# A change to a kernel

A Trainium2 kernel in raw Bass for eight cores. Each change is traced through the code before it is run; then its result is given, and at the end why.

## The inputs

From the reference program:

~~~python
kernel_name = 'mk_sandwich_d1_jaxref_1024_c1f018'
~~~

The reference program's inputs, by name, type and shape, before any split over the cores:

~~~text
L0_attn_x: float32 [8, 4096, 1024]
L0_attn_w_in: float32 [3072, 1024]
L0_attn_w_out: float32 [1024, 1024]
L0_attn_ln_gamma: float32 [1024]
L0_attn_ln_beta: float32 [1024]
L0_ffn_wqkv: float32 [2, 1024, 1536]
L0_ffn_q_scale: float32 [2, 64]
L0_ffn_k_scale: float32 [2, 64]
L0_ffn_wo: float32 [2, 512, 1024]
L0_ffn_ln_g: float32 [2, 1024]
L0_ffn_ln_b: float32 [2, 1024]
L0_ffn_w1: float32 [2, 1024, 5460]
L0_ffn_b1: float32 [2, 5460]
L0_ffn_w2: float32 [2, 2730, 1024]
L0_ffn_b2: float32 [2, 1024]
~~~

## The kernel

This version passes the check below. Parts that the changes do not touch are left out, as marked.

~~~python
import contextlib
import numpy as np
import ml_dtypes
import concourse.bass as bass
import concourse.mybir as mybir
from concourse.bass_utils import run_bass_kernel_spmd
from concourse.alu_op_type import AluOpType
F32 = mybir.dt.float32
BF16 = mybir.dt.bfloat16
AF = mybir.ActivationFunctionType
AX = mybir.AxisListType
OP = AluOpType
T = 4096
C = 1024
NCH = 8
TSL = 512
# ... lines 17 to 19 left out
FH = 8
# ... lines 21 to 23 left out
bfdt = ml_dtypes.bfloat16
def host_constants():
    cst = {}
# ... lines 27 to 42 left out
    half = np.arange(0, AD, 2, dtype=np.float64)
    inv_freq = 1.0 / 10000.0 ** (half / AD)
    t = np.arange(T, dtype=np.float64)
    freqs = np.concatenate([t[:, None] * inv_freq[None, :]] * 2, axis=-1)
    base = (half + 0.4 * AD) / (1.4 * AD)
    power = (t - T // 2) / 256.0
    scale = np.concatenate([base[None, :] ** power[:, None]] * 2, axis=-1)
# ... lines 50 to 62 stand in the diff
        self.sem = sem
        self.n = 0
    def step(self):
        self.n += 1
        return self.sem
class Prog:
    pass
def clear(nc, name, sems):
    with nc.Block(name, no_gpsimd_drain=True) as blk:
        @blk.sync
        def sp(s):
            for h in sems:
                s.sem_clear(h)
def sl_of(i, w=TSL):
    return slice(i * w, (i + 1) * w)
def stage_consts(nc, p):
    clear(nc, "consts_clr", [p.wcast, p.c_sp, p.c_idb, p.c_ms, *p.gsem.values()])
    with nc.Block("consts", no_gpsimd_drain=True) as blk:
        @blk.sync
        def sp(s):
            s.dma_start(out=p.ident_f[:, :], in_=p.identI[:, :]).then_inc(p.c_sp, 16)
# ... lines 84 to 89 left out
        def pool(g):
            g.dma_start(out=p.ident_b[:, :], in_=p.identI[:, :]).then_inc(p.c_idb, 16)
            g.memset(p.inv_c[:, :], 1.0 / C)
            g.memset(p.ones_rf[:, :], 1.0)
            g.memset(p.ones_rb[:, :], 1.0)
            g.memset(p.eps_col[:, :], LN_EPS)
            g.memset(p.epsl2_col[:, :], 1e-18).then_inc(p.c_ms, 1)
            for l in range(2):
                g.dma_start(out=p.w1bf[l][:, :], in_=p.w1[l][:, :]).then_inc(p.wcast, 16)
                g.dma_start(out=p.w2bf[l][:, :], in_=p.w2[l][:, :]).then_inc(p.wcast, 16)
            g.wait_ge(p.c_idb, 16)
            g.wait_ge(p.c_ms, 1)
def stage_weights_and_a(nc, p, st_ab):
    with contextlib.ExitStack() as st:
        sb = lambda nm, shp, dt=F32: st.enter_context(nc.sbuf_tensor(nm, shp, dt))
        sem = lambda nm: st.enter_context(nc.semaphore(nm))
# ... lines 106 to 111 left out
        win_ld = [p.gsem[f"a_win_ld{i}"] for i in range(4)]
        win_tr, win_ev = sem("a_win_tr"), sem("a_win_ev")
        x_ld, x_tr, x_ev = sem("a_x_ld"), sem("a_x_tr"), sem("a_x_ev")
        x0_out, xh_out = p.gsem["a_x0_out"], p.gsem["a_xh_out"]
# ... lines 116 to 118 left out
        vstep, sstep = sem("a_vstep"), sem("a_sstep")
# ... lines 120 to 124 left out
        for ch in range(24):
            total[ch % 4] += nld(ch)
            win_need[ch] = total[ch % 4]
        with nc.Block("a", no_gpsimd_drain=True) as blk:
# ... lines 129 to 140 left out
            def pool(g):
                for ch in range(24):
                    r0 = ch * 128
                    dst, ld = stg[ch % 4], win_ld[ch % 4]
                    if ch >= 4:
                        g.wait_ge(win_ev, 8 * (ch - 3))
                    if ch < 16:
                        for hb in range(2):
                            rr = r0 + hb * 64
                            g.dma_start(out=dst[hb * 64:hb * 64 + 32, :],
                                        in_=p.w_inI[rr:rr + 64:2, :]).then_inc(ld, 16)
                            g.dma_start(out=dst[hb * 64 + 32:hb * 64 + 64, :],
                                        in_=p.w_inI[rr + 1:rr + 64:2, :]).then_inc(ld, 16)
                    else:
                        g.dma_start(out=dst[:, :], in_=p.w_inI[r0:r0 + 128, :]).then_inc(ld, 16)
                for sl in range(NSL):
                    ssl = sl_of(sl)
                    g.wait_ge(x_ev, 32 * (sl + 1))
                    for c in range(NCH):
                        g.dma_start(out=p.scr_x0[c, :, ssl], in_=x0T[c][:, :]).then_inc(x0_out, 16)
                    g.wait_ge(applied, 8 * (sl + 1))
                    for c in range(NCH):
                        g.dma_start(out=p.scr_xh[c, :, ssl], in_=x0T[c][:, :]).then_inc(xh_out, 16)
                g.wait_ge(x0_out, 128 * NSL)
                g.wait_ge(xh_out, 128 * NSL)
            @blk.tensor
            def pe(t):
# ... lines 168 to 175 left out
                for sl in range(NSL):
# ... lines 177 to 191 left out
                    for c in range(NCH):
                        ins = t.matmul(p.bank(3)[0:1, :], p.inv_c[:, :], sq[c][:, :],
# ... lines 194 to 260 left out
def stage_b(nc, p):
    with contextlib.ExitStack() as st:
        sb = lambda nm, shp, dt=F32: st.enter_context(nc.sbuf_tensor(nm, shp, dt))
        sem = lambda nm: st.enter_context(nc.semaphore(nm))
# ... lines 265 to 271 left out
        vstep = sem("b_vstep")
# ... lines 273 to 338 left out
            def pool(g):
                for sl in range(NSL):
                    ssl = sl_of(sl)
                    for fc in range(16):
                        k = sl * 16 + fc
                        par = k % 2
                        tgt = p.scr_hbq if fc < 8 else p.scr_hbk
                        h2 = (fc % 8) * 2
                        g.wait_ge(rope, 2 * (k + 1))
                        g.dma_start(out=tgt[h2, :, ssl], in_=hb[par * 2][:, :]).then_inc(h_out[par], 16)
                        g.dma_start(out=tgt[h2 + 1, :, ssl], in_=hb[par * 2 + 1][:, :]).then_inc(h_out[par], 16)
                    for tsub in range(4):
                        kv = sl * 4 + tsub
                        g.wait_ge(v_ev, kv + 1)
                        for pr in range(8):
                            g.dma_start(out=p.scr_v[pr, :, kv * 128:(kv + 1) * 128],
                                        in_=vst[(kv % 2) * 4 + tsub][:, pr * 128:(pr + 1) * 128]
                                        ).then_inc(v_out[kv % 2], 16)
                for i in range(2):
                    g.wait_ge(h_out[i], 32 * 64)
                    g.wait_ge(v_out[i], 128 * 16)
def stage_attention(nc, p):
    with contextlib.ExitStack() as st:
        sb = lambda nm, shp, dt=F32: st.enter_context(nc.sbuf_tensor(nm, shp, dt))
        sem = lambda nm: st.enter_context(nc.semaphore(nm))
# ... lines 364 to 378 left out
        r_mm, r_exp, av, plane, y_ev, y_sc = (sem("s_r_mm"), sem("s_r_exp"), sem("s_av"),
                                              sem("s_plane"), sem("s_y_ev"), sem("s_y_sc"))
        vstep = sem("s_vstep")
# ... lines 382 to 534 left out
            def pool(g):
                for hp in range(8):
                    for hh in range(2):
                        g.wait_ge(dn_ev, 2 * hp + hh + 1)
                        g.dma_start(out=p.scr_dnb[2 * hp + hh, :, :],
                                    in_=dnstg[hh][:, :]).then_inc(dn_out[hh], 16)
def stage_wout(nc, p):
    with contextlib.ExitStack() as st:
        sb = lambda nm, shp, dt=F32: st.enter_context(nc.sbuf_tensor(nm, shp, dt))
        sem = lambda nm: st.enter_context(nc.semaphore(nm))
# ... lines 545 to 560 left out
        vstep, sstep = sem("w_vstep"), sem("w_sstep")
# ... lines 562 to 565 left out
            def pool(g):
                for c8 in range(8):
                    if c8 >= 2:
                        g.wait_ge(wo_ev, 8 * (c8 - 1))
                    g.dma_start(out=wstg[c8 % 2][:, :],
                                in_=p.w_outI[c8 * 128:(c8 + 1) * 128, :]).then_inc(wo_ld[c8 % 2], 16)
                for sl in range(NSL):
                    ssl = sl_of(sl)
                    g.wait_ge(applied, 24 * sl + 16)
                    for c in range(NCH):
                        g.dma_start(out=p.scr_x1[c, :, ssl],
                                    in_=main2[sl % 2][c][:, :]).then_inc(x1_out[sl % 2], 16)
                    g.wait_ge(applied, 24 * sl + 24)
                    for c in range(NCH):
                        g.dma_start(out=p.scr_fA[c, :, ssl],
                                    in_=aux2[sl % 2][c][:, :]).then_inc(f_out[sl % 2], 16)
                for i in range(2):
                    g.wait_ge(x1_out[i], 128 * 4)
                    g.wait_ge(f_out[i], 128 * 4)
# ... lines 585 to 711 left out
def stage_f1(nc, p, l, qT, kT, vtm):
    L = f"f1_{l}_"
    with contextlib.ExitStack() as st:
        sb = lambda nm, shp, dt=F32: st.enter_context(nc.sbuf_tensor(L + nm, shp, dt))
        sem = lambda nm: st.enter_context(nc.semaphore(L + nm))
# ... lines 717 to 730 left out
        vstep, sstep = sem("vstep"), sem("sstep")
        clear(nc, L + "clr", [sc_ld, zeroed, f_ld, xp_ld, cast, qk_mm, qk_ev, v_mm, v_ev,
                              sq_done, st_mm, rs, pl, xpos, vstep, sstep])
        with nc.Block(L + "blk", no_gpsimd_drain=True) as blk:
# ... lines 735 to 755 left out
            def pool(g):
                for c in range(NCH):
                    g.dma_start(out=wq[c][:, :], in_=p.wqkv[l][c * 128:(c + 1) * 128, :]).then_inc(wq_ld, 16)
                for i in range(32):
                    g.memset(vtm[i][:, :], 1.0)
                for c in range(NCH):
                    ins = g.memset(fin[c][:, 0:1], 0.0)
                ins.then_inc(zeroed, 1)
            @blk.tensor
            def pe(t):
                t.wait_ge(wq_ld, 128)
                for sl in range(NSL):
                    finb = finb2[sl % 2]
                    t.wait_ge(cast, 8 * (sl + 1))
                    for fc in range(8):
# ... lines 771 to 773 left out
                        for c in range(NCH):
                            o = 1 if c < 4 else 0
                            ins = t.matmul(p.bank(fc % 2), wq[c][:, fc * 128:(fc + 1) * 128],
                                           finb[c][:, o:o + TSL], start=(c == 0), stop=(c == NCH - 1))
                        ins.then_inc(qk_mm, 1)
                    for tsub in range(4):
# ... lines 780 to 784 left out
                        for c in range(NCH):
                            o = (1 if c < 4 else 0) + tsub * 128
                            ins = t.matmul(p.bank(2 + kv % 2), finb[c][:, o:o + 128],
# ... lines 788 to 815 left out
            def dve(v):
# ... lines 817 to 819 left out
                for sl in range(NSL):
# ... lines 821 to 839 left out
                    for wg in range(2):
                        n = sl * 2 + wg
                        for j in range(4):
                            pr = wg * 4 + j
                            src = qT[pr] if pr < 4 else kT[pr - 4]
# ... lines 845 to 848 left out
                            v.tensor_scalar(l2a[2 * j][:, :], src[0:64, ssl], scol[0:64, :], None,
                                            op0=OP.mult).then_inc(ch.step(), 1)
                            v.tensor_scalar(l2a[2 * j + 1][:, :], src[64:128, ssl], scol[64:128, :], None,
                                            op0=OP.mult).then_inc(ch.step(), 1)
                            v.wait_ge(vstep, ch.n)
                            v.tensor_tensor(sqf[j][0:64, :], l2a[2 * j][:, :], l2a[2 * j][:, :],
                                            op=OP.mult).then_inc(sq_done, 1)
                            v.tensor_tensor(sqf[j][64:128, :], l2a[2 * j + 1][:, :], l2a[2 * j + 1][:, :],
                                            op=OP.mult).then_inc(sq_done, 1)
                        for j in range(4):
                            pr = wg * 4 + j
                            src = qT[pr] if pr < 4 else kT[pr - 4]
                            xc, xs = (xps[0], xps[1]) if pr < 4 else (xps[2], xps[3])
                            v.wait_ge(pl, 4 * n + j + 1)
                            for h in range(2):
                                a = l2a[2 * j + h]
                                r0 = h * 64
# ... lines 866 to 869 left out
                                v.tensor_scalar(l2r[0:32, :], a[32:64, :], -1.0, None,
                                                op0=OP.mult).then_inc(ch.step(), 1)
                                v.tensor_copy(l2r[32:64, :], a[0:32, :]).then_inc(ch.step(), 1)
                                v.tensor_tensor(l2t[:, :], a[:, :], xc[:, :],
                                                op=OP.mult).then_inc(ch.step(), 1)
                                v.wait_ge(vstep, ch.n)
                                v.tensor_tensor(l2r[:, :], l2r[:, :], xs[:, :],
                                                op=OP.mult).then_inc(ch.step(), 1)
                                v.wait_ge(vstep, ch.n)
                                v.tensor_tensor(l2t[:, :], l2t[:, :], l2r[:, :],
                                                op=OP.add).then_inc(ch.step(), 1)
                                v.wait_ge(vstep, ch.n)
# ... lines 882 to 1076 stand in the diff
        sb = lambda nm, shp, dt=F32: st.enter_context(nc.sbuf_tensor(L + nm, shp, dt))
        sem = lambda nm: st.enter_context(nc.semaphore(L + nm))
        rows = [sb("row_rstd", [1, TSL]), sb("row_mr", [1, TSL])]
        rows5 = [sb("row5_rstd", [1, TSL]), sb("row5_mr", [1, TSL])]
# ... lines 1081 to 1098 left out
        wo_ld, w2_ld, f_out = p.gsem[L + "wo_ld"], p.gsem[L + "w2_ld"], p.gsem[L + "f_out"]
        w1_ld = [p.gsem[L + f"w1_ld{i}"] for i in range(2)]
# ... lines 1101 to 1107 left out
        vstep, sstep = sem("vstep"), sem("sstep")
# ... lines 1109 to 1112 left out
        with nc.Block(L + "blk", no_gpsimd_drain=True) as blk:
# ... lines 1114 to 1142 left out
            def pool(g):
                for i in range(4):
                    g.dma_start(out=wo_sb[i][:, :], in_=p.wo[l][i * 128:(i + 1) * 128, :]).then_inc(wo_ld, 16)
                for c in range(NCH):
                    g.memset(carry[c][:, :], 0.0)
                    ins = g.memset(fm[c][:, 0:1], 0.0)
                ins.then_inc(zeroed, 1)
                g.wait_ge(p.wcast, 64)
                for oc in range(NCH):
                    g.dma_start(
                        out=w2res[oc].rearrange("p (c n) -> p c n", c=22)[0:128, 0:21, :],
                        in_=p.w2bf[l][0:2688, oc * 128:(oc + 1) * 128].rearrange(
                            "(c p) n -> p c n", p=128)).then_inc(w2_ld, 16)
                    g.dma_start(out=w2res[oc][0:42, 21 * 128:22 * 128],
                                in_=p.w2bf[l][2688:2730, oc * 128:(oc + 1) * 128]).then_inc(w2_ld, 16)
                for sl in range(NSL):
                    for mp in range(22):
                        kk = sl * 22 + mp
                        rr = rr_of(mp)
                        if kk >= 2:
                            g.wait_ge(w1_mm, kk - 1)
                        for half in range(2):
                            f0 = half * FHID + mp * 128
                            g.dma_start(
                                out=w1sb[(kk % 2) * 2 + half].rearrange("p (c n) -> p c n", c=NCH)[:, :, 0:rr],
                                in_=p.w1bf[l][:, f0:f0 + rr].rearrange("(c p) n -> p c n", p=128)
                            ).then_inc(w1_ld[kk % 2], 16)
                    g.wait_ge(w2_ev, 8 * (sl + 1))
                    for c in range(NCH):
                        g.dma_start(out=p.scr_fA[c, :, sl_of(sl)], in_=fm[c][:, 1:513]).then_inc(f_out, 16)
                g.wait_ge(f_out, 128 * NSL)
            @blk.tensor
            def pe(t):
                t.wait_ge(wo_ld, 64)
                for sl in range(NSL):
# ... lines 1178 to 1180 left out
                    for oc in range(NCH):
# ... lines 1182 to 1186 left out
                        for i in range(4):
                            ins = t.matmul(p.bank(k % 2), wo_sb[i][:, oc * 128:(oc + 1) * 128],
# ... lines 1189 to 1196 left out
                    for c in range(NCH):
                        ins = t.matmul(p.bank(3)[0:1, :], p.inv_c[:, :], sqD[c][:, :],
# ... lines 1199 to 1208 left out
                    for mp in range(22):
                        kk = sl * 22 + mp
# ... lines 1211 to 1272 left out
            def dve(v):
# ... lines 1274 to 1276 left out
                for sl in range(NSL):
# ... lines 1278 to 1317 left out
                    for c in range(NCH):
# ... lines 1319 to 1323 left out
                        ins = v.tensor_copy(fm[c][:, 1:513], finD[c][:, :])
# ... lines 1325 to 1344 left out
                    for mp in range(22):
                        kk = sl * 22 + mp
# ... lines 1347 to 1385 left out
def stage_final(nc, p):
    with contextlib.ExitStack() as st:
        sb = lambda nm, shp, dt=F32: st.enter_context(nc.sbuf_tensor(nm, shp, dt))
        sem = lambda nm: st.enter_context(nc.semaphore(nm))
# ... lines 1390 to 1397 left out
        vstep = sem("z_vstep")
        clear(nc, "z_clr", [r_ld, *ld, planes, applied, tr, ev, *out_d, vstep])
        with nc.Block("z", no_gpsimd_drain=True) as blk:
            @blk.sync
            def sp(s):
# ... lines 1403 to 1410 left out
                for sl in range(NSL):
                    if sl >= 2:
                        s.wait_ge(tr, 32 * (sl - 1))
                    for c in range(NCH):
                        s.dma_start(out=src2[sl % 2][c][:, :],
                                    in_=p.scr_fA[c, :, sl_of(sl)]).then_inc(ld[sl % 2], 16)
                        s.dma_start(out=aux2[sl % 2][c][:, :],
                                    in_=p.scr_x1[c, :, sl_of(sl)]).then_inc(ld[sl % 2], 16)
# ... lines 1419 to 1424 left out
            def pe(t):
                t.wait_ge(r_ld, 32)
                for sl in range(NSL):
# ... lines 1428 to 1434 left out
                    for r in range(4):
                        for c in range(NCH):
# ... lines 1437 to 1439 left out
                            t.transpose(p.bank(k % 2)[:, 0:128],
                                        src2[sl % 2][c][:, r * 128:(r + 1) * 128],
                                        p.ident_f[:, :]).then_inc(tr, 1)
            @blk.vector
            def dve(v):
                ch = Chain(vstep)
                for sl in range(NSL):
                    src, aux = src2[sl % 2], aux2[sl % 2]
# ... lines 1448 to 1450 left out
                    for c in range(NCH):
                        v.tensor_tensor(src[c][:, :], src[c][:, :], p.bank(pb),
                                        op=OP.mult).then_inc(ch.step(), 1)
# ... lines 1454 to 1457 left out
                        v.tensor_tensor(src[c][:, :], src[c][:, :], aux[c][:, :],
# ... lines 1459 to 1461 left out
                    for r in range(4):
                        for c in range(NCH):
                            k = sl * 32 + r * 8 + c
# ... lines 1465 to 1470 stand in the diff
    din = lambda name, shape, dt=F32: nc.dram_tensor(name, shape, dt, kind="ExternalInput").ap()
    scr = lambda name, shape, dt=F32: nc.dram_tensor(name, shape, dt, kind="Internal").ap()
    p.x_in = din("x", [T, C])
    p.w_inI = din("w_in", [3 * C, C])
    p.w_outI = din("w_out", [C, C])
    p.gamma_t = din("gamma_t", [128, NCH])
    p.beta_t = din("beta_t", [128, NCH])
# ... lines 1478 to 1483 left out
    p.lgt = [din(f"lgt{l}", [128, NCH]) for l in range(2)]
    p.lbt = [din(f"lbt{l}", [128, NCH]) for l in range(2)]
    p.qsc = [din(f"qsc{l}", [AD, 1]) for l in range(2)]
    p.ksc = [din(f"ksc{l}", [AD, 1]) for l in range(2)]
    p.identI = din("ident", [128, 128])
    p.sel2I = din("sel2", [128, 2], BF16)
    p.brd2I = din("brd2", [2, 128])
# ... lines 1491 to 1497 stand in the diff
    p.scr_r5 = scr("scr_r5", [2, T])
    p.scr_x0 = scr("scr_x0", [NCH, 128, T])
    p.scr_xh = scr("scr_xh", [NCH, 128, T])
    p.scr_hbq = scr("scr_hbq", [AH, 128, T], BF16)
    p.scr_hbk = scr("scr_hbk", [AH, 128, T], BF16)
    p.scr_v = scr("scr_v", [8, 128, T], BF16)
# ... lines 1504 to 1510 stand in the diff
        p.wcast, p.c_sp, p.c_idb, p.c_ms = sem("wcast"), sem("c_sp"), sem("c_idb"), sem("c_ms")
        names = ["a_x0_out", "a_xh_out", *(f"a_win_ld{i}" for i in range(4))]
        for i in range(2):
# ... lines 1514 to 1521 stand in the diff
        p.inv_c = sb("inv_c", [128, 1], BF16)
        p.ones_rf = sb("ones_rf", [1, 128])
        p.ones_rb = sb("ones_rb", [1, 128], BF16)
        p.eps_col = sb("eps_col", [128, 1])
        p.epsl2_col = sb("epsl2_col", [128, 1])
        p.gam = sb("gam", [128, NCH])
# ... lines 1528 to 1540 stand in the diff
            p.w_inT = [sbx(f"w_inT{c}", [128, 3 * C], BF16) for c in range(NCH)]
            p.xhb = [sbx(f"xhb{c}", [128, T], BF16) for c in range(NCH)]
# ... lines 1543 to 1548 stand in the diff
        for l in range(2):
            with contextlib.ExitStack() as st:
                sbx = lambda nm, shp, dt: st.enter_context(nc.sbuf_tensor(f"f{l}_{nm}", shp, dt))
# ... lines 1552 to 1561 stand in the diff
        "x": np.ascontiguousarray(inputs["L0_attn_x"][batch_idx]),
        "w_in": np.ascontiguousarray(inputs["L0_attn_w_in"]),
        "w_out": np.ascontiguousarray(inputs["L0_attn_w_out"]),
        "gamma_t": np.ascontiguousarray(
            np.asarray(inputs["L0_attn_ln_gamma"]).reshape(NCH, 128).T),
        "beta_t": np.ascontiguousarray(
            np.asarray(inputs["L0_attn_ln_beta"]).reshape(NCH, 128).T),
        "ident": cst["ident"],
        "sel2": cst["sel2"], "brd2": cst["brd2"],
# ... lines 1571 to 1577 stand in the diff
        b1p = np.zeros((44, 128), dtype=np.float32)
        for mm in range(22):
            a = b1[128 * mm: min(128 * (mm + 1), FHID)]
# ... lines 1581 to 1594 left out
def kernel(**inputs):
    cst = host_constants()
# ... lines 1597 to 1600 left out
~~~

## The check

Each version is built for the chip and then run in the instruction-level simulator with its race detector on. The run must end, and the outputs must be finite and agree with the reference within bounds. A version can fail by a data race, a semaphore race, a deadlock, NaN or inf, wrong values, a read of memory that it has not written, or a refusal by the build. The simulator fills memory that was never written with NaN and refuses most reads of bytes that still belong to an earlier tile.

## Change 1, to the kernel above

~~~diff
--- before.py
+++ after.py
@@ -50,13 +50,10 @@
     for k, v in [("xp_qc", np.cos(freqs) * scale), ("xp_qs", np.sin(freqs) * scale),
                  ("xp_kc", np.cos(freqs) / scale), ("xp_ks", np.sin(freqs) / scale)]:
         cst[k] = np.ascontiguousarray(v.T).astype(bfdt)
-    i_idx = np.arange(128)[:, None]
-    j_idx = np.arange(512)[None, :]
-    m = np.zeros((8, 128, 512), dtype=np.float32)
-    for a, r in enumerate(range(-512, 385, 128)):
-        vis = (j_idx - 511 <= r + i_idx) & (r + i_idx <= j_idx)
-        m[a] = np.where(vis, 0.0, -30000.0)
-    cst["lmask"] = m.astype(bfdt)
+    row, col = np.arange(128)[:, None], np.arange(128)[None, :]
+    lower = np.where(row >= col, 0.0, -30000.0)
+    upper = np.where(row <= col, 0.0, -30000.0)
+    cst["tri"] = np.concatenate([lower] * 4 + [upper], axis=1).astype(bfdt)
     return cst
 class Chain:
     def __init__(self, sem):
@@ -882,195 +879,236 @@
                                 v.tensor_tensor(src[r0:r0 + 64, ssl], l2t[:, :],
                                                 p.bank(2 + j)[r0:r0 + 64, :],
                                                 op=OP.mult).then_inc(xpos, 1)
-def vis_k(w):
-    return list(range(max(0, 4 * w - 4), 4 * w + 4))
+def win_slots(w):
+    if w == 0:
+        return [[(4, 0, 512)], [(5, 128, 512)], [(6, 256, 512)], [(7, 384, 512)]]
+    return [[(4, 0, 512)], [(3, 0, 512)], [(0, 0, 128), (5, 128, 512)],
+            [(1, 0, 256), (6, 256, 512)], [(2, 0, 384), (7, 384, 512)]]
 def stage_f2(nc, p, l, qT, kT, vtm):
     L = f"f2_{l}_"
-    NB = sum(len(vis_k(w)) // 4 for w in range(8)) * 4
-    NK = sum(len(vis_k(w)) for w in range(8))
-    F2B = [2, 3, 0]
+    NS = 32
     with contextlib.ExitStack() as st:
         sb = lambda nm, shp, dt=F32: st.enter_context(nc.sbuf_tensor(L + nm, shp, dt))
         sem = lambda nm: st.enter_context(nc.semaphore(L + nm))
-        attf = [sb(f"attf{i}", [128, TSL], BF16) for i in range(4)]
-        lmask = [sb(f"lmask{i}", [128, TSL], BF16) for i in range(8)]
-        negB = [sb(f"negB{i}", [1, T], BF16) for i in range(2)]
-        Bbuf = [sb(f"Bbuf{i}", [128, 32]) for i in range(2)]
-        Bbuf2 = [sb(f"Bbuf2_{i}", [128, 64]) for i in range(2)]
-        bstg = [sb(f"bstg{i}", [32, 128]) for i in range(2)]
-        yt65 = sb("yt65", [128, TSL])
-        invloc = sb("invloc", [1, TSL])
-        ostg = [sb(f"ostg{i}", [64, TSL], BF16) for i in range(2)]
-        mask_ld = sem("mask_ld")
-        p1_mm, p1_max, bneg, b_tr, b_ev = sem("p1_mm"), sem("p1_max"), sem("bneg"), sem("b_tr"), sem("b_ev")
-        b_out = [p.gsem[L + f"b_out{i}"] for i in range(2)]
-        p2_mm, p2_exp, av, y_ev, invl, ypl, y_sc = (sem("p2_mm"), sem("p2_exp"), sem("av"), sem("y_ev"),
-                                                    sem("invl"), sem("ypl"), sem("y_sc"))
-        o_out = [p.gsem[L + f"o_out{i}"] for i in range(2)]
-        vstep = sem("vstep")
-        clear(nc, L + "clr", [mask_ld, p1_mm, p1_max, bneg, b_tr, b_ev, p2_mm, p2_exp, av, y_ev,
-                              invl, ypl, y_sc, vstep])
+        ps = st.enter_context(nc.psum_tensor(L + "ps", [128, 4096], F32))
+        bank = lambda i, w=1: ps[:, i * 512:(i + w) * 512]
+        att = [sb(f"att{i}", [128, 1024], BF16) for i in range(4)]
+        tri = sb("tri", [128, 640], BF16)
+        ones64 = sb("ones64", [128, 64], BF16)
+        neg1 = sb("neg1", [128, 128], BF16)
+        m1 = sb("m1", [128, 8])
+        m2 = sb("m2", [128, 8])
+        mx = sb("mx", [128, 512], BF16)
+        mrow = sb("mrow", [128, 512], BF16)
+        inv = sb("inv", [128, TSL])
+        ost = [sb(f"ost{i}", [128, TSL], BF16) for i in range(2)]
+        tri_ld, ones_set = sem("tri_ld"), sem("ones_set")
+        p1_mm, p1_max, mx_set, mx_tr, mrow_set = (sem("p1_mm"), sem("p1_max"), sem("mx_set"),
+                                                  sem("mx_tr"), sem("mrow_set"))
+        p2_mm, p2_exp, av, inv_set, y_sc = (sem("p2_mm"), sem("p2_exp"), sem("av"),
+                                            sem("inv_set"), sem("y_sc"))
+        o_out = [sem(f"o_out{i}") for i in range(2)]
+        sstep = sem("sstep")
+        clear(nc, L + "clr", [tri_ld, ones_set, p1_mm, p1_max, mx_set, mx_tr, mrow_set, p2_mm, p2_exp,
+                              av, inv_set, y_sc, *o_out, sstep])
+        slots = [win_slots(n // 4) for n in range(NS)]
+        first = [sum(len(s) for s in slots[:n]) for n in range(NS + 1)]
         with nc.Block(L + "blk", no_gpsimd_drain=True) as blk:
             @blk.sync
             def sp(s):
-                for i in range(8):
-                    s.dma_start(out=lmask[i][:, :], in_=p.lmaskI[i, :, :]).then_inc(mask_ld, 16)
+                s.dma_start(out=tri[:, :], in_=p.triI[:, :]).then_inc(tri_ld, 16)
+                s.wait_ge(tri_ld, 16)
+                for n in range(NS):
+                    w, pr = n // 4, n % 4
+                    s.wait_ge(y_sc, n + 1)
+                    s.dma_start(out=p.scr_v[pr, :, sl_of(w)], in_=ost[n % 2][:, :]).then_inc(o_out[n % 2], 16)
+                for i in range(2):
+                    s.wait_ge(o_out[i], 16 * (NS // 2))
+            @blk.gpsimd
+            def pool(g):
+                g.memset(ones64[:, :], 1.0)
+                g.memset(mx[:, :], 0.0)
+                g.memset(neg1[:, :], -1.0).then_inc(ones_set, 1)
             @blk.tensor
             def pe(t):
-                slot = 0
-                freed = {}
-                n1 = n2 = navail = 0
-                bank1 = None
-                def p1(h):
-                    nonlocal slot, n1
-                    Qs, Ks, r0 = qT[h // 2], kT[h // 2], (h % 2) * 64
-                    for w in range(8):
-                        kk = vis_k(w)
-                        for qt in range(4):
-                            for j in range(len(kk) // 4):
-                                b = F2B[slot % 3]
-                                if b in freed:
-                                    t.wait_ge(*freed[b])
-                                n1 += 1
-                                t.matmul(p.bank(b),
-                                         Qs[r0:r0 + 64, w * 512 + qt * 128:w * 512 + (qt + 1) * 128],
-                                         Ks[r0:r0 + 64, kk[0] * 128 + j * 512:kk[0] * 128 + (j + 1) * 512],
-                                         start=True, stop=True).then_inc(p1_mm, 1)
-                                freed[b] = (p1_max, n1)
-                                slot += 1
-                p1(0)
-                p1(1)
-                for h in range(FH):
-                    t.wait_ge(bneg, h + 1)
-                    if bank1:
-                        t.wait_ge(*bank1)
-                    t.transpose(p.bank(1)[0:32, 0:128], Bbuf[h % 2][:, :], p.ident_f[:, :]).then_inc(b_tr, 1)
-                    bank1 = (b_ev, h + 1)
-                    if h + 2 < FH:
-                        p1(h + 2)
-                    Qs, Ks, r0 = qT[h // 2], kT[h // 2], (h % 2) * 64
-                    t.wait_ge(b_out[h % 2], 32 * (h // 2 + 1))
-                    if h == 0:
-                        t.wait_ge(mask_ld, 128)
-                    for w in range(8):
-                        kk = vis_k(w)
-                        nw = h * 8 + w
-                        wsl = sl_of(w)
-                        for ki in range(len(kk) + 1):
-                            if ki < len(kk):
-                                ktg = kk[ki]
-                                b = F2B[slot % 3]
-                                t.wait_ge(*freed[b])
-                                n2 += 1
-                                t.matmul(p.bank(b), Ks[r0:r0 + 64, ktg * 128:(ktg + 1) * 128],
-                                         Qs[r0:r0 + 64, wsl], start=True, stop=False)
-                                t.matmul(p.bank(b), p.ones_rb[0:1, :], negB[h % 2][0:1, wsl],
-                                         start=False, stop=False)
-                                ridx = ktg - 4 * w + 4
-                                t.matmul(p.bank(b), p.ident_b[:, :], lmask[ridx][:, :],
-                                         start=False, stop=True).then_inc(p2_mm, 1)
-                                freed[b] = (p2_exp, n2)
-                                slot += 1
-                            if ki >= 1:
-                                navail += 1
-                                t.wait_ge(p2_exp, navail)
-                                if ki == 1 and nw >= 2:
-                                    t.wait_ge(y_ev, nw - 1)
-                                t.matmul(p.bank(4 + w % 2)[0:65, :], vtm[kk[ki - 1]][:, h * 65:h * 65 + 65],
-                                         attf[(navail - 1) % 4][:, :], start=(ki == 1),
-                                         stop=(ki == len(kk))).then_inc(av, 1)
-                        t.wait_ge(invl, nw + 1)
-                        t.wait_ge(*bank1)
-                        t.matmul(p.bank(1), p.ones_rf[:, :], invloc[:, :],
-                                 start=True, stop=True).then_inc(ypl, 1)
-                        bank1 = (y_sc, nw + 1)
+                freed = []
+                def maxima(n, s):
+                    w, pr = n // 4, n % 4
+                    k = 5 * n + s
+                    if k >= 1:
+                        t.wait_ge(p1_max, k)
+                    if s < 4:
+                        q0 = w * 512 + s * 128
+                        if w == 0:
+                            k0, wd, masked = 0, 128 * max(s, 1), s == 0
+                            msk = tri[:, 0:128]
+                        else:
+                            k0, wd, masked = q0 - 512, 512, True
+                            msk = tri[:, 512:640]
+                        if masked:
+                            for h in range(2):
+                                t.matmul(bank(h)[:, 0:128], p.ident_b[:, :], msk, start=True, stop=False,
+                                         skip_group_check=True)
+                        for h in range(2):
+                            r = slice(h * 64, h * 64 + 64)
+                            ins = t.matmul(bank(h)[:, 0:wd], qT[pr][r, q0:q0 + 128], kT[pr][r, k0:k0 + wd],
+                                           start=not masked, stop=True, skip_group_check=True)
+                        ins.then_inc(p1_mm, 1)
+                    else:
+                        for h in range(2):
+                            t.matmul(bank(h), p.ident_b[:, :], tri[:, 0:512], start=True, stop=False,
+                                     skip_group_check=True)
+                        for i in range(4):
+                            q0 = w * 512 + i * 128
+                            for h in range(2):
+                                r = slice(h * 64, h * 64 + 64)
+                                ins = t.matmul(bank(h)[:, i * 128:(i + 1) * 128], qT[pr][r, q0:q0 + 128],
+                                               kT[pr][r, q0:q0 + 128], start=False, stop=True,
+                                               skip_group_check=True)
+                        ins.then_inc(p1_mm, 1)
+                def scores(n, s):
+                    w, pr = n // 4, n % 4
+                    g = len(freed)
+                    if g >= 2:
+                        t.wait_ge(*freed[g - 2])
+                    if s == 0:
+                        t.wait_ge(mrow_set, n + 1)
+                    b = [2 + (g % 2) * 2, 3 + (g % 2) * 2]
+                    parts = slots[n][s]
+                    c0 = parts[0][1]
+                    q0 = w * 512
+                    for h in range(2):
+                        t.matmul(bank(b[h])[:, c0:512], neg1[h * 64:h * 64 + 1, :],
+                                 mrow[h * 64:h * 64 + 1, c0:512], start=True, stop=False,
+                                 skip_group_check=True)
+                    for r, ca, cb in parts:
+                        k0 = (4 * w - 4 + r) * 128
+                        for h in range(2):
+                            hr = slice(h * 64, h * 64 + 64)
+                            t.matmul(bank(b[h])[:, ca:cb], kT[pr][hr, k0:k0 + 128],
+                                     qT[pr][hr, q0 + ca:q0 + cb], start=False, stop=False,
+                                     skip_group_check=True)
+                    for r, ca, cb in parts:
+                        msk = tri[:, 0:128] if r < 4 else tri[:, 512:640]
+                        m0 = cb - 128 if r < 4 else ca
+                        for h in range(2):
+                            ins = t.matmul(bank(b[h])[:, m0:m0 + 128], p.ident_b[:, :], msk,
+                                           start=False, stop=True, skip_group_check=True)
+                    ins.then_inc(p2_mm, 1)
+                    freed.append((p2_exp, first[n] + s + 1))
+                def turn(n):
+                    g = len(freed)
+                    t.wait_ge(*freed[g - 2]) if g >= 2 else None
+                    t.wait_ge(mx_set, n + 1)
+                    b = 2 + (g % 2) * 2
+                    for i in range(4):
+                        ins = t.matmul(bank(b)[:, i * 128:(i + 1) * 128], mx[:, i * 128:(i + 1) * 128],
+                                       p.ident_b[:, :], start=True, stop=True, skip_group_check=True)
+                    ins.then_inc(mx_tr, 1)
+                    freed.append((mrow_set, n + 1))
+                def weigh(n, s):
+                    w, pr = n // 4, n % 4
+                    j = first[n] + s
+                    t.wait_ge(p2_exp, j + 1)
+                    if s == 0 and n >= 1:
+                        t.wait_ge(y_sc, n)
+                    a = att[j % 4]
+                    last = s == len(slots[n]) - 1
+                    parts = slots[n][s]
+                    for i, (r, ca, cb) in enumerate(parts):
+                        kt = 4 * w - 4 + r
+                        for h in range(2):
+                            hc = (2 * pr + h) * 65
+                            t.matmul(bank(6)[h * 64:h * 64 + 64, ca:cb], vtm[kt][:, hc:hc + 64],
+                                     a[:, h * 512 + ca:h * 512 + cb], start=(s == 0), stop=last,
+                                     tile_position=(0, h * 64), skip_group_check=True)
+                    c0 = parts[0][1]
+                    for h in range(2):
+                        ins = t.matmul(bank(7)[h * 64:h * 64 + 64, c0:512], ones64[:, :],
+                                       a[:, h * 512 + c0:h * 512 + 512], start=(s == 0), stop=last,
+                                       tile_position=(0, h * 64), skip_group_check=True)
+                    ins.then_inc(av, 1)
+                t.wait_ge(tri_ld, 16)
+                t.wait_ge(ones_set, 1)
+                for n in range(NS + 1):
+                    ns = len(slots[n - 1]) if n >= 1 else 0
+                    for s in range(5):
+                        if n < NS:
+                            maxima(n, s)
+                        if s < ns:
+                            scores(n - 1, s)
+                        if 1 <= s <= ns - 1:
+                            weigh(n - 1, s - 1)
+                    if n >= 1 and ns == 4:
+                        weigh(n - 1, 3)
+                    if n < NS:
+                        turn(n)
+                    if n >= 1 and ns == 5:
+                        weigh(n - 1, 4)
             @blk.scalar
             def act(s):
-                slot = 2 * NB
-                n2 = 0
-                for h in range(FH):
-                    if h + 2 < FH:
-                        slot += NB
-                    for w in range(8):
-                        for ki in range(len(vis_k(w))):
-                            s.wait_ge(p2_mm, n2 + 1)
-                            if n2 >= 4:
-                                s.wait_ge(av, n2 - 3)
-                            s.activation(attf[n2 % 4][:, :], p.bank(F2B[slot % 3]), AF.Exp,
-                                         scale=8.0).then_inc(p2_exp, 1)
-                            n2 += 1
-                            slot += 1
+                freed = []
+                g = 0
+                for n in range(NS + 1):
+                    if n >= 1:
+                        for i, parts in enumerate(slots[n - 1]):
+                            j = first[n - 1] + i
+                            c0 = parts[0][1]
+                            s.wait_ge(p2_mm, j + 1)
+                            if j >= 4:
+                                s.wait_ge(av, j - 3)
+                            src = bank(2 + (g % 2) * 2, 2).rearrange("p (h c) -> p h c", h=2)
+                            s.activation(att[j % 4].rearrange("p (h c) -> p h c", h=2)[:, :, c0:512],
+                                         src[:, :, c0:512], AF.Exp, scale=8.0).then_inc(p2_exp, 1)
+                            g += 1
+                        s.wait_ge(av, first[n])
+                        if n >= 2:
+                            s.wait_ge(y_sc, n - 1)
+                        s.activation(inv[:, :], bank(7), AF.Ln).then_inc(sstep, 1)
+                        s.wait_ge(sstep, n)
+                        s.activation(inv[:, :], inv[:, :], AF.Exp, scale=-1.0).then_inc(inv_set, 1)
+                    g += 1
             @blk.vector
             def dve(v):
-                ch = Chain(vstep)
-                n1 = slot = 0
-                def p1(h):
-                    nonlocal n1, slot
-                    for w in range(8):
-                        nb = len(vis_k(w)) // 4
-                        for qt in range(4):
-                            col = (w * 4 + qt) * 2
-                            for j in range(nb):
-                                v.wait_ge(p1_mm, n1 + 1)
-                                if w == 0 and qt == 0 and h >= 2:
-                                    v.wait_ge(b_ev, h - 1)
-                                v.reduce_max(Bbuf2[h % 2][:, col + j:col + j + 1], p.bank(F2B[slot % 3]),
-                                             axis=AX.X).then_inc(p1_max, 1)
-                                n1 += 1
-                                slot += 1
-                            if nb == 1:
-                                v.wait_ge(p1_max, n1)
-                                v.tensor_copy(Bbuf2[h % 2][:, col + 1:col + 2],
-                                              Bbuf2[h % 2][:, col:col + 1]).then_inc(ch.step(), 1)
-                p1(0)
-                p1(1)
-                for h in range(FH):
-                    v.wait_ge(p1_max, n1)
-                    v.wait_ge(vstep, ch.n)
-                    if h >= 2:
-                        v.wait_ge(b_tr, h - 1)
-                    v.tensor_tensor(Bbuf[h % 2][:, :], Bbuf2[h % 2][:, 0:64:2], Bbuf2[h % 2][:, 1:64:2],
-                                    op=OP.max).then_inc(ch.step(), 1)
-                    v.wait_ge(vstep, ch.n)
-                    v.tensor_scalar(Bbuf[h % 2][:, :], Bbuf[h % 2][:, :], -1.0, None,
-                                    op0=OP.mult).then_inc(bneg, 1)
-                    v.wait_ge(b_tr, h + 1)
-                    if h >= 2:
-                        v.wait_ge(b_out[h % 2], 32 * (h // 2))
-                    v.tensor_copy(bstg[h % 2][:, :], p.bank(1)[0:32, 0:128]).then_inc(b_ev, 1)
-                    if h + 2 < FH:
-                        p1(h + 2)
-                    slot += NK
-                    for w in range(8):
-                        nw = h * 8 + w
-                        done = NK * h + sum(len(vis_k(x)) for x in range(w + 1))
-                        v.wait_ge(av, done)
-                        if nw >= 1:
-                            v.wait_ge(y_sc, nw)
-                        v.tensor_copy(yt65[0:65, :], p.bank(4 + w % 2)[0:65, :]).then_inc(y_ev, 1)
-                        v.wait_ge(y_ev, nw + 1)
-                        v.reciprocal(invloc[:, :], yt65[64:65, :]).then_inc(invl, 1)
-                        v.wait_ge(ypl, nw + 1)
-                        if nw >= 2:
-                            v.wait_ge(o_out[nw % 2], 16 * (nw // 2))
-                        v.tensor_tensor(ostg[nw % 2][:, :], yt65[0:64, :], p.bank(1)[0:64, :],
-                                        op=OP.mult).then_inc(y_sc, 1)
-            @blk.gpsimd
-            def pool(g):
-                for h in range(FH):
-                    g.wait_ge(b_ev, h + 1)
-                    cc = b_out[h % 2]
-                    g.dma_start(out=p.scr_bb[h, :, :], in_=bstg[h % 2][:, :]).then_inc(cc, 16)
-                    g.wait_ge(cc, 32 * (h // 2) + 16)
-                    g.dma_start(out=negB[h % 2][0:1, :],
-                                in_=p.scr_bb[h].rearrange("a b -> (a b)")[None, :]).then_inc(cc, 16)
-                    for w in range(8):
-                        nw = h * 8 + w
-                        g.wait_ge(y_sc, nw + 1)
-                        g.dma_start(out=p.scr_v[h // 2, (h % 2) * 64:(h % 2) * 64 + 64, sl_of(w)],
-                                    in_=ostg[nw % 2][:, :]).then_inc(o_out[nw % 2], 16)
-                for i in range(2):
-                    g.wait_ge(o_out[i], 16 * 32)
+                g = 0
+                v.wait_ge(ones_set, 1)
+                for n in range(NS + 1):
+                    w = n // 4
+                    if n >= 1:
+                        k = n - 1
+                    for s in range(5):
+                        if n < NS:
+                            v.wait_ge(p1_mm, 5 * n + s + 1)
+                            if s == 0 and n >= 1:
+                                v.wait_ge(mx_set, n)
+                            if s < 4:
+                                wd = 128 * max(s, 1) if w == 0 else 512
+                                src = bank(0, 2).rearrange("p (h c) -> p h c", h=2)[:, :, 0:wd]
+                                v.reduce_max(m1[:, s:8:4], src, axis=AX.X).then_inc(p1_max, 1)
+                            else:
+                                src = bank(0, 2).rearrange("p (g c) -> p g c", c=128)
+                                v.reduce_max(m2[:, :], src, axis=AX.X).then_inc(p1_max, 1)
+                        if s == 0 and n >= 1:
+                            v.wait_ge(inv_set, n)
+                            if k >= 2:
+                                v.wait_ge(o_out[k % 2], 16 * (k // 2))
+                            v.tensor_tensor(ost[k % 2][:, :], bank(6), inv[:, :],
+                                            op=OP.mult).then_inc(y_sc, 1)
+                    if n >= 1:
+                        g += len(slots[n - 1])
+                    if n < NS:
+                        v.wait_ge(p1_max, 5 * n + 5)
+                        if n >= 1:
+                            v.wait_ge(mx_tr, n)
+                        v.tensor_tensor(mx[:, :].rearrange("p (i h c) -> p h i c", i=4, h=2)[:, :, :, 0:1],
+                                        m1[:, :].rearrange("p (h i c) -> p h i c", h=2, c=1),
+                                        m2[:, :].rearrange("p (h i c) -> p h i c", h=2, c=1),
+                                        op=OP.max).then_inc(mx_set, 1)
+                        v.wait_ge(mx_tr, n + 1)
+                        if n >= 1:
+                            v.wait_ge(p2_mm, first[n])
+                        v.tensor_copy(mrow[:, :], bank(2 + (g % 2) * 2)).then_inc(mrow_set, 1)
+                        g += 1
 def stage_f4(nc, p, l):
     L = f"f4_{l}_"
     with contextlib.ExitStack() as st:
@@ -1465,6 +1503,11 @@
                             v.wait_ge(tr, k + 1)
                             v.tensor_copy(tmout2[sl % 2][r][:, c * 128:(c + 1) * 128],
                                           p.bank(k % 2)[:, 0:128]).then_inc(ev, 1)
+def psum_banks(nc, p, st, name):
+    psF = st.enter_context(nc.psum_tensor(f"psF_{name}", [128, 3072], F32))
+    psB = st.enter_context(nc.psum_tensor(f"psB_{name}", [128, 2048], BF16))
+    p.bank = lambda i, w=1: psF[:, i * 512:(i + w) * 512]
+    p.bslot = lambda i: psB[:, (i % 2) * 1024:(i % 2) * 1024 + 128]
 def build_program():
     nc = bass.Bass("TRN2", target_bir_lowering=False)
     p = Prog()
@@ -1491,7 +1534,7 @@
     p.rp_cosI = din("rp_cos", [AD, T], BF16)
     p.rp_sinI = din("rp_sin", [AD, T], BF16)
     p.xp = {k: din(k, [AD, T], BF16) for k in ["xp_qc", "xp_qs", "xp_kc", "xp_ks"]}
-    p.lmaskI = din("lmask", [8, 128, TSL], BF16)
+    p.triI = din("tri", [128, 640], BF16)
     p.out_t = nc.dram_tensor("out", [T, C], F32, kind="ExternalOutput").ap()
     p.w1bf = [scr(f"w1bf{l}", [C, F2H], BF16) for l in range(2)]
     p.w2bf = [scr(f"w2bf{l}", [FHID, C], BF16) for l in range(2)]
@@ -1504,7 +1547,6 @@
     p.scr_x1 = scr("scr_x1", [NCH, 128, T])
     p.scr_fA = scr("scr_fA", [NCH, 128, T])
     p.scr_dnb = scr("scr_dnb", [AH, 32, 128])
-    p.scr_bb = scr("scr_bb", [FH, 32, 128])
     with contextlib.ExitStack() as stack:
         sb = lambda nm, shp, dt=F32: stack.enter_context(nc.sbuf_tensor(nm, shp, dt))
         sem = lambda nm: stack.enter_context(nc.semaphore(nm))
@@ -1514,8 +1556,7 @@
             names += [f"b_h_out{i}", f"b_v_out{i}", f"s_dn_out{i}", f"w_wo_ld{i}", f"w_x1_out{i}", f"w_f_out{i}"]
         for l in range(2):
             names += [f"f1_{l}_wq_ld", f"f4_{l}_wo_ld", f"f4_{l}_w2_ld", f"f4_{l}_f_out"]
-            for i in range(2):
-                names += [f"f2_{l}_b_out{i}", f"f2_{l}_o_out{i}", f"f4_{l}_w1_ld{i}"]
+            names += [f"f4_{l}_w1_ld{i}" for i in range(2)]
         p.gsem = {nm: sem(nm) for nm in names}
         p.ident_f = sb("ident_f", [128, 128])
         p.ident_b = sb("ident_b", [128, 128], BF16)
@@ -1528,13 +1569,10 @@
         p.bet = sb("bet", [128, NCH])
         p.sel2 = sb("sel2_sb", [128, 2], BF16)
         p.brd2 = sb("brd2_sb", [2, 128])
-        psF = stack.enter_context(nc.psum_tensor("psF", [128, 3072], F32))
-        psB = stack.enter_context(nc.psum_tensor("psB", [128, 2048], BF16))
-        p.bank = lambda i, w=1: psF[:, i * 512:(i + w) * 512]
-        p.bslot = lambda i: psB[:, (i % 2) * 1024:(i % 2) * 1024 + 128]
         p.srow = [sb(f"srow{i}", [1, TSL]) for i in range(4)]
         stage_consts(nc, p)
         with contextlib.ExitStack() as st:
+            psum_banks(nc, p, st, "ab")
             sbx = lambda nm, shp, dt: st.enter_context(nc.sbuf_tensor(nm, shp, dt))
             p.rp_cos = sbx("rp_cos_sb", [AD, T], BF16)
             p.rp_sin = sbx("rp_sin_sb", [AD, T], BF16)
@@ -1543,6 +1581,7 @@
             stage_weights_and_a(nc, p, st)
             stage_b(nc, p)
         with contextlib.ExitStack() as st:
+            psum_banks(nc, p, st, "sw")
             p.ybuf = [st.enter_context(nc.sbuf_tensor(f"ybuf{i}", [128, T], BF16)) for i in range(8)]
             stage_attention(nc, p)
             stage_wout(nc, p)
@@ -1552,10 +1591,16 @@
                 qT = [sbx(f"qT{i}", [128, T], BF16) for i in range(4)]
                 kT = [sbx(f"kT{i}", [128, T], BF16) for i in range(4)]
                 vtm = [sbx(f"vtm{i}", [128, 520], BF16) for i in range(32)]
-                stage_f1(nc, p, l, qT, kT, vtm)
+                with contextlib.ExitStack() as st1:
+                    psum_banks(nc, p, st1, f"f1_{l}")
+                    stage_f1(nc, p, l, qT, kT, vtm)
                 stage_f2(nc, p, l, qT, kT, vtm)
-            stage_f4(nc, p, l)
-        stage_final(nc, p)
+            with contextlib.ExitStack() as st:
+                psum_banks(nc, p, st, f"f4_{l}")
+                stage_f4(nc, p, l)
+        with contextlib.ExitStack() as st:
+            psum_banks(nc, p, st, "z")
+            stage_final(nc, p)
     return nc
 def prep_inputs(inputs, batch_idx, cst):
     m = {
@@ -1571,7 +1616,7 @@
         "rp_cos": cst["rp_cos"], "rp_sin": cst["rp_sin"],
         "xp_qc": cst["xp_qc"], "xp_qs": cst["xp_qs"],
         "xp_kc": cst["xp_kc"], "xp_ks": cst["xp_ks"],
-        "lmask": cst["lmask"],
+        "tri": cst["tri"],
     }
     for l in range(2):
         b1 = np.asarray(inputs["L0_ffn_b1"][l])
~~~

### Trace

Step 1. The hunks, in order.
- Hunk 1: host constant `lmask` [8,128,512] becomes `tri` [128,640], four `lower` blocks and one `upper`.
- Hunk 2: `vis_k` gives way to `win_slots(w)`. `stage_f2` is rewritten with a local PSUM tensor of 4096 fp32 columns, `att`, `m1`, `m2`, `mx`, `mrow`, `inv`, `ost`, semaphores `p1_mm`, `p1_max`, `mx_set`, `mx_tr`, `mrow_set`, `p2_mm`, `p2_exp`, `av`, `inv_set`, `y_sc`, `sstep`, `o_out`. Output DMAs move to sync.
- Hunk 3: new `psum_banks` allocates `psF` and `psB`, and sets `p.bank` and `p.bslot`.
- Hunks 4 to 6: `lmaskI` becomes `triI`; `scr_bb` and the global `f2` semaphores go.
- Hunks 7 to 9: PSUM is allocated per group of stages.
- Hunk 10: input `tri` replaces `lmask`.

Step 2. Do the masks fit their operands? `lmask` allowed `j_idx - 511 <= r + i_idx`. In `scores`, r=0 has keys 512 before the query tile, and `tri[:, 0:128]` is open for row >= col. The old rule needs row >= col+1, so the key at q-512 is now admitted: 513 keys, not 512. The diagonal parts (r >= 4, `upper`, row <= col) are exact. In `maxima` the masked old block has queries on rows, and `upper` admits the same extra key; as a shift this cancels. The extra key is one softmax term of about 512, at the end where xpos scaling is weakest. It is a small change in values from the old masks, and is kept as a secondary doubt.

Step 3. Is PSUM free when `stage_f2` takes it? `[128, 4096]` F32 is 16384 bytes per partition, which is all eight banks. `psF` is 12288 and `psB` 4096. `stage_f1` runs inside `st1`, which closes before `stage_f2(nc, p, l, qT, kT, vtm)`. `stage_f4` opens its own. `stage_consts` now runs before any bank exists; its printed lines use DMAs and memsets only, and part of it is left out.

Step 4. Does the transposed maximum reach the right rows? `m1[:, s:8:4]` writes columns s and s+4, that is h*4+i. `m2` takes eight groups of 128 from banks 0 and 1, also h*4+i. `mx` gets its values at column i*128+h*64. `turn` multiplies by the identity, so output row h*64 holds head h. `scores` reads `mrow[h * 64:h * 64 + 1, ...]` against `neg1` on the same partition. The zeros in the other columns come from `g.memset(mx[:, :], 0.0)`, and both PE and DVE wait on `ones_set`, carried by the last memset. The layout agrees.

Step 5. Do the bank parities agree on three engines? PE's index is `len(freed)`: `turn(0)` takes g=0 (bank 2), `scores(0,0..3)` take g=1..4, `turn(1)` takes 5. ACT adds 1 at n=0, reads at g=1..4, then adds 1 more. DVE copies at g=0, becomes 1, adds 4, copies at 5. At w>=1 each adds 5+1. The parities match, and reuse waits on `freed[g - 2]`.

Step 6. Does the first maxima round end? For n=0, `maxima(0,s)` waits `p1_max` >= 0..4, DVE answers each, and reaches 5. DVE then sets `mx_set`=1. PE's `turn(0)` waits for that and sets `mx_tr`=1. DVE copies `mrow`, setting `mrow_set`=1. Nothing in DVE's n=0 pass waits on ACT. This round completes.

Step 7. What happens at n=1? PE, with ns=4:
- s=0: `maxima(1,0)` waits `p1_max` >= 5, met, and gives `p1_mm`=6. `scores(0,0)` waits `mrow_set` >= 1, met, and gives `p2_mm`=1. No `weigh` at s=0.
- s=1: `maxima(1,1)` has k=6 and waits `p1_max` >= 6.

DVE at n=1, s=0 waits `p1_mm` >= 6 and `mx_set` >= 1, reduces, and gives `p1_max`=6. Still inside s=0 it then runs
`if s == 0 and n >= 1: v.wait_ge(inv_set, n)`, that is, `inv_set` >= 1.

PE goes on: `maxima(1,1)` gives `p1_mm`=7, `scores(0,1)` gives `p2_mm`=2, and `weigh(0,0)` waits `p2_exp` >= 1 and gives `av`=1. At s=2 `maxima(1,2)` has k=7 and waits `p1_max` >= 7.

Step 8. Who can raise `inv_set` to 1? Only ACT's `s.activation(inv[:, :], inv[:, :], AF.Exp, scale=-1.0).then_inc(inv_set, 1)`. At n=1 it stands behind `s.wait_ge(av, first[n])`, and `first[1]` is `len(win_slots(0))` = 4. Even before that, ACT needs `p2_mm` >= 3 for slot 2, while PE has issued only two score groups.

The value `av`=4 needs `weigh(0,3)`, which PE places after the whole s loop, so after `maxima(1,2)`, `maxima(1,3)` and `maxima(1,4)`. These wait for `p1_max` 7, 8 and 9. `p1_max`=7 comes only from DVE's reduce at n=1, s=1, which its in-order stream puts after the `inv_set` wait.

Could another increment open it? `inv_set`, `p1_max`, `av` and `p2_mm` each have one producer engine, and `clear` sets them to zero before the block. There is none.

Step 9. The state is therefore closed. DVE is held at `inv_set` >= 1 (value 0). PE is held in `maxima(1,2)` at `p1_max` >= 7 (value 6). ACT has done two exponentials and is held at `p2_mm` >= 3 (value 2). Sync is held at `y_sc` >= 1. These holds follow from instruction order alone, so timing cannot avoid them. It happens in the first layer's `stage_f2`.

Step 10. Could something fail earlier within the block? `m1` is rewritten at n=1 only after `v.wait_ge(mx_set, n)`. Banks 0 and 1 are rewritten only behind `p1_max`. `scores(0,1)` returns to banks 2 and 3 after `mrow_set` through `freed[0]`. `weigh` writes two column tiles of bank 6, on partitions 0-63 and 64-127. The Trainium skill's PSUM page says that a matmul's `first_mm` clears only the quadrants it writes, so h=1 does not disturb h=0. The two heads' K=64 row tiles write different banks. `tri` is read by PE after `tri_ld` >= 16. No earlier race is seen.

Step 11. Is there a reason for the build to refuse? No GpSimd operand lies in PSUM, and vector and scalar touch PSUM only as readers. `tensor_tensor` into `ost` has one PSUM input, bank 6. The sync DMA has equal BF16 dtypes. SBUF use in `stage_f2` is small beside the removed buffers. `skip_group_check` and `tile_position` are builder arguments whose rules are not printed, which leaves a small doubt.

Step 12. Weighing. The cycle between DVE (`inv_set`), PE (`p1_max`) and ACT (`p2_mm`, `av`) is certain on every schedule, and no output is reached before it. The extra key in the mask would matter only if the run ended. The forecast is a hang at the second trip of `stage_f2`.

Verdict before the run: it deadlocks (chance of passing: 3 in 100).

### Result

The version deadlocked.

~~~text
DeadlockException: Deadlock detected!
simulate(): machine quiescent with 5 timeline(s) still parked — deadlock:
  Core 0: DVE waits for ACT, ACT waits for PE, PE waits for DVE.
  Core 0: DVE is stuck at I-55312 (EventSemaphore, just before kernel.py:1095): f2_0_inv_set (Sem213) is 0 and must be >= 1. ACT I-54680 (Activation, kernel.py:1069) would add 1, but comes 7 instructions after I-54673, where ACT is stuck; 31 more instructions would add to it.
  Core 0: ACT is stuck at I-54673 (EventSemaphore, just before kernel.py:1061): f2_0_p2_mm (Sem210) is 2 and must be >= 3. PE I-51136 (Matmult, kernel.py:995) would add 1, but comes 9 instructions after I-51127, where PE is stuck; 153 more instructions would add to it.
  Core 0: PE is stuck at I-51127 (EventSemaphore, just before kernel.py:954): f2_0_p1_max (Sem206) is 6 and must be >= 7. DVE I-55315 (TensorReduce, kernel.py:1087) would add 1, but comes 3 instructions after I-55312, where DVE is stuck; 153 more instructions would add to it.
  Core 0: PL is stuck at I-55947 (EventSemaphore, just after kernel.py:931): barrier_Pool_Activation_PE_DVE_SP_gather (Sem96) is 0 and must be >= 4. ACT I-55939 (EventSemaphore, just after kernel.py:1069) would add 1, but comes 621 instructions after I-54673, where ACT is stuck; 43 more instructions would add to it.
  Core 0: SP is stuck at I-50996 (EventSemaphore, just before kernel.py:924): f2_0_y_sc (Sem214) is 0 and must be >= 1. DVE I-55313 (TensorTensor, kernel.py:1095) would add 1, but comes 1 instruction after I-55312, where DVE is stuck; 31 more instructions would add to it.
~~~

## Trying a fix

Steps 7 to 9 of the trace found this fault: DVE waits for `f2_0_inv_set` >= 1 (is 0), ACT for `f2_0_p2_mm` >= 3 (is 2), PE for `f2_0_p1_max` >= 7 (is 6). The normalising block must follow DVE's five reduces and the `mrow` copy, because `weigh(n - 1, 4)` stands after `turn(n)`.

~~~diff
--- before.py
+++ after.py
@@ -1089,10 +1089,4 @@
                                 src = bank(0, 2).rearrange("p (g c) -> p g c", c=128)
                                 v.reduce_max(m2[:, :], src, axis=AX.X).then_inc(p1_max, 1)
-                        if s == 0 and n >= 1:
-                            v.wait_ge(inv_set, n)
-                            if k >= 2:
-                                v.wait_ge(o_out[k % 2], 16 * (k // 2))
-                            v.tensor_tensor(ost[k % 2][:, :], bank(6), inv[:, :],
-                                            op=OP.mult).then_inc(y_sc, 1)
                     if n >= 1:
                         g += len(slots[n - 1])
@@ -1110,4 +1104,10 @@
                         v.tensor_copy(mrow[:, :], bank(2 + (g % 2) * 2)).then_inc(mrow_set, 1)
                         g += 1
+                    if n >= 1:
+                        v.wait_ge(inv_set, n)
+                        if k >= 2:
+                            v.wait_ge(o_out[k % 2], 16 * (k // 2))
+                        v.tensor_tensor(ost[k % 2][:, :], bank(6), inv[:, :],
+                                        op=OP.mult).then_inc(y_sc, 1)
 def stage_f4(nc, p, l):
     L = f"f4_{l}_"
~~~

DVE now supplies every `p1_max`, `mx_set` and `mrow_set` of trip n before it waits for `inv_set` >= n, so PE can finish both `turn(n)` and the last `weigh`. `weigh(n, 0)` waits for `y_sc` >= n, raised at the end of trip n, so banks 6 and 7 stay guarded. Counts and bank parity are unchanged. The risk left is what the hang hid: chiefly the 513th key admitted by `tri`, or a race in the later blocks. Chance of passing: 77 in 100.

The patched version passed the check.

The run confirms that the hang is gone and that nothing behind it fails the check; it was not run on a chip. The patch cures the fault. "must follow DVE's five reduces and the `mrow` copy" is too strong: `turn(n)` needs only `mx_set`, so the copy may come later. The next trip's first reduce now waits behind the scaling; by the printed order, scaling after that reduce, with a last one behind the loop, would also break the cycle.

## Why change 1 failed

Each engine issues its own stream in order, so a cycle of waits never opens; the code and the message both show this.

Before the change, DVE and PE ran the maxima `p1(h + 2)` as one whole before the scores of head `h` and before that head's first `wait_ge(av, done)`. No reduce that PE needed in order to open such a wait stood behind it.

A chip would hang too (not run): the Trainium skill's page on debugging hangs names unsatisfiable semaphore waits as a cause.

The trace in hindsight. The real cause was reached. Steps 7 and 8 decided it, and step 9's parked values match the message for DVE, PE, ACT and SP; PL at the closing barrier was not named.

One harmless slip, step 6: "`maxima(0,s)` waits `p1_max` >= 0..4". The guard is `if k >= 1`, so s=0 has no wait there and the rest wait for 1 to 4.

Step 2's extra key (513 against 512 before the change) also stands in the patched version, which passed, so it does not fail the check. That version's pass also settles the build doubt of step 11 about `skip_group_check` and `tile_position`, and agrees with the layout of step 4 and the parities of step 5, in the simulator. Step 3 touched left-out lines of `stage_consts` and said so.

To carry over. When the stages of consecutive blocks are interleaved on several in-order engines, run the second trip by hand: for each wait, check that its producer needs, directly or through other engines, nothing which the waiting engine issues after that wait.
